# A change to a kernel

A Trainium2 kernel in raw Bass for eight cores. Each change is traced through the code before it is run; then its result is given, and at the end why.

## The inputs

From the reference program:

~~~python
kernel_name = 'mk_prb_d1_jaxref_4096_41db02'
def setup_inputs(seed: int = 0):
    np.random.seed(seed)
    _w = jnp.asarray
    def _L0_attn_setup():
        import math
        import jax, jax.numpy as jnp
        import numpy as np
        IN_F, OUT_F, HID = (4096, 4096, 4096)
        WINDOW, STRIPES = (6, 3)
        def make_sparse_mask(n_in=IN_F, n_out=OUT_F, window=WINDOW, stripes=STRIPES):
            m = np.zeros((n_in, n_out), dtype=np.float32)
            stride = int(math.sqrt(n_in))
            for k in range(stripes):
                ps = stride * k
                for i in range(0, n_in, window):
                    m[ps + i:ps + i + window, i:i + window] = 1.0
            mb = m.astype(bool)
            return jnp.asarray((mb | mb.T).astype(np.float32))
        key = jax.random.key(seed)
        k1, k2, k3, k4 = jax.random.split(key, 4)
        scale = 1.0 / math.sqrt(IN_F)
        x = jax.random.normal(k1, (8, 768, IN_F), dtype=jnp.float32)
        w1 = jax.random.normal(k2, (HID, IN_F), dtype=jnp.float32) * scale
        w2 = jax.random.normal(k3, (OUT_F, HID), dtype=jnp.float32) * scale
        b2 = jax.random.normal(k4, (OUT_F,), dtype=jnp.float32) * scale
        return {'x': x, 'w1': w1, 'w2': w2, 'b2': b2, 'sparse_mask': make_sparse_mask()}
    _L0_attn_in = _L0_attn_setup()
    def _L0_ffn_setup():
        import jax, jax.numpy as jnp
        import numpy as np
        HIDDEN = 4096
        SPARSITY_RATIO = 0.1
        BLOCK_SIZE = max(1, int(HIDDEN * SPARSITY_RATIO * 2))
        def _block_diag_mask(h: int, block_size: int) -> jnp.ndarray:
            idx = jnp.arange(h) // block_size
            return idx[:, None] == idx[None, :]
        key = jax.random.key(seed)
        kx, kw = jax.random.split(key)
        x = jax.random.normal(kx, (8, 2048, HIDDEN), dtype=jnp.float32)
        mask = _block_diag_mask(HIDDEN, BLOCK_SIZE)
        eye = jnp.eye(HIDDEN, dtype=jnp.float32)
        W = eye + 0.1 * jax.random.normal(kw, (HIDDEN, HIDDEN), dtype=jnp.float32)
        W = W * mask.astype(jnp.float32) + eye * (~mask).astype(jnp.float32)
        return {'x': x, 'W': W, 'mask': mask}
    _L0_ffn_in = _L0_ffn_setup()
    _d = {
        "L0_attn_x": _L0_attn_in["x"],
        "L0_attn_w1": _L0_attn_in["w1"],
        "L0_attn_w2": _L0_attn_in["w2"],
        "L0_attn_b2": _L0_attn_in["b2"],
        "L0_attn_sparse_mask": _L0_attn_in["sparse_mask"],
        "L0_ffn_W": _L0_ffn_in["W"],
        "L0_ffn_mask": _L0_ffn_in["mask"],
    }
    _x0 = _d["L0_attn_x"]
    _d["L0_attn_x"] = jax.random.normal(jax.random.fold_in(jax.random.key(seed), 1), (2, 4096, 4096), dtype=_x0.dtype)
    del _x0
    return _d
~~~

## The kernel

This version passes the check below.

~~~python
import numpy as np
import concourse.bass as bass
import concourse.mybir as mybir
from concourse.bass_utils import run_bass_kernel_spmd
from contextlib import ExitStack
F32 = mybir.dt.float32
BF16 = mybir.dt.bfloat16
U8 = mybir.dt.uint8
AF = mybir.ActivationFunctionType
ALU = mybir.AluOpType
AX = mybir.AxisListType
NT = 8192
D = 4096
TS = 512
SC = 32
RC = 64
EPS = 1e-5
NB = 8
EARLY = 6
XS = 8
NQ = 8
NGR = RC // 4
UB = 7
NEGM, EX2E, MSQ, VAR, SD, RSTD, NMR, TOT = 0, 4, 8, 12, 16, 20, 24, 28
def build_program():
    nc = bass.Bass("TRN2", target_bir_lowering=False)
    x_in = nc.dram_tensor("x_in", [RC, 128, D], F32, kind="ExternalInput").ap()
    xres_in = nc.dram_tensor("xres_in", [NT, TS], F32, kind="ExternalInput").ap()
    w1_in = nc.dram_tensor("w1_in", [NB, 128, SC * 512], F32, kind="ExternalInput").ap()
    w2_in = nc.dram_tensor("w2_in", [128, SC * TS], F32, kind="ExternalInput").ap()
    b2_in = nc.dram_tensor("b2_in", [128, TS], F32, kind="ExternalInput").ap()
    sm_in = nc.dram_tensor("sm_in", [D, TS], F32, kind="ExternalInput").ap()
    W_in = nc.dram_tensor("W_in", [128, SC * TS], F32, kind="ExternalInput").ap()
    fm_in = nc.dram_tensor("fm_in", [128, SC * TS], U8, kind="ExternalInput").ap()
    perm_in = nc.dram_tensor("perm_in", [128, 128], F32, kind="ExternalInput").ap()
    diag_in = nc.dram_tensor("diag_in", [128, 96], F32, kind="ExternalInput").ap()
    out_t = nc.dram_tensor("out_t", [NT, TS], F32, kind="ExternalOutput").ap()
    with ExitStack() as es:
        E = es.enter_context
        Ab = E(nc.sbuf_tensor("Ab", [128, SC * TS], BF16))
        WmT = E(nc.sbuf_tensor("WmT", [128, SC * TS], BF16))
        w2T = E(nc.sbuf_tensor("w2T", [128, SC * TS], BF16))
        w1r = E(nc.sbuf_tensor("w1r", [128, 8 * 2048], BF16))
        xi = E(nc.sbuf_tensor("xi", [128, 2 * D], BF16))
        aux = E(nc.sbuf_tensor("aux", [128, 6 * TS], F32))
        acc = E(nc.sbuf_tensor("acc", [128, TS], F32))
        csA = E(nc.sbuf_tensor("csA", [128, TS], F32))
        csW = E(nc.sbuf_tensor("csW", [128, TS], F32))
        b2B = E(nc.sbuf_tensor("b2B", [128, TS], F32))
        ta = E(nc.sbuf_tensor("ta", [128, 2 * TS], F32))
        Tq = E(nc.sbuf_tensor("Tq", [128, 1024], F32))
        S = E(nc.sbuf_tensor("S", [128, 1024], F32))
        yb = E(nc.sbuf_tensor("yb", [128, 6 * TS], F32))
        tb = E(nc.sbuf_tensor("tb", [128, 2 * TS], F32))
        tv = E(nc.sbuf_tensor("tv", [128, 2 * TS], F32))
        perm = E(nc.sbuf_tensor("perm", [128, 128], BF16))
        diag = E(nc.sbuf_tensor("diag", [128, 96], F32))
        ones = E(nc.sbuf_tensor("ones", [128, 128], F32))
        onesb = E(nc.sbuf_tensor("onesb", [128, 128], BF16))
        R = E(nc.sbuf_tensor("R", [128, 32], F32))
        Rr = E(nc.sbuf_tensor("Rr", [128, 32], F32))
        R3 = E(nc.sbuf_tensor("R3", [128, 96], BF16))
        Pd = E(nc.sbuf_tensor("Pd", [128, 96], F32))
        stt = E(nc.sbuf_tensor("stt", [128, 3 * 36], F32))
        ps = [E(nc.psum_tensor(f"ps{i}", [128, 512], F32)) for i in range(8)]
        allsems = []
        def sem(name):
            s = E(nc.semaphore("sm_" + name))
            allsems.append(s)
            return s
        c_ld = [sem(f"c_ld{i}") for i in range(3)]
        w2_ld = [sem(f"w2_ld{i}") for i in range(8)]
        w1_ld = [sem(f"w1_ld{i}") for i in range(8)]
        sm_ld = [sem(f"sm_ld{i}") for i in range(6)]
        x_ld = [sem(f"x_ld{i}") for i in range(XS)]
        W_ld = [sem(f"W_ld{i}") for i in range(3)]
        fm_ld = [sem(f"fm_ld{i}") for i in range(3)]
        xr_ld = [sem(f"xr_ld{i}") for i in range(6)]
        stored = [sem(f"stored{i}") for i in range(6)]
        w1_used = sem("w1_used")
        a_mm = sem("a_mm")
        unit_mm = sem("unit_mm")
        sumw_mm = sem("sumw_mm")
        small_mm = sem("small_mm")
        a_ev = sem("a_ev")
        acc_op = sem("acc_op")
        ones_set = sem("ones_set")
        x_sum = sem("x_sum")
        xsq_read = sem("xsq_read")
        chain = sem("chain")
        r3_set = sem("r3_set")
        var_set = sem("var_set")
        st_set = sem("st_set")
        y_ev = sem("y_ev")
        f_ev = sem("f_ev")
        small_ev = sem("small_ev")
        x_sq = sem("x_sq")
        y_raw = sem("y_raw")
        sumw_ev = sem("sumw_ev")
        sd_set = sem("sd_set")
        prep_a = sem("prep_a")
        prep_b = sem("prep_b")
        prep_v = sem("prep_v")
        gelu_done = sem("gelu_done")
        w_mask = sem("w_mask")
        u_a = sem("u_a")
        u_op = sem("u_op")
        pre_v = sem("pre_v")
        pre_g = sem("pre_g")
        nums = [s.num for s in allsems]
        assert max(nums) - min(nums) + 1 == len(nums), "sems not contiguous"
        nc.gpsimd.sem_clear(range(min(nums), max(nums) + 1))
        nc.all_engine_barrier()
        w2T32 = w2T.ap().rearrange("p (c t) -> p c t", t=TS)
        Ab32 = Ab.ap().rearrange("p (c t) -> p c t", t=TS)
        WmT32 = WmT.ap().rearrange("p (c t) -> p c t", t=TS)
        w1s = w1r.ap().rearrange("p (s d c) -> p s d c", s=8, c=512)
        fms = aux.ap().bitcast(BF16)
        xsq = w1r.ap()[:, 8192:16384].bitcast(F32)
        def xt(j):
            s = j % XS
            if s < 2:
                return xi[:, s * D:(s + 1) * D]
            if s < 4:
                return w1r[:, (s - 2) * D:(s - 1) * D]
            return w2T[:, (s - 4) * D:(s - 3) * D]
        def xc(j, c):
            return xt(j).rearrange("p (h k l) -> p h k l", h=8, l=4)[:, c // 4, :, c % 4]
        def x_count(j):
            return 16 * (j // XS + 1)
        def auxs(k):
            return aux[:, (k % 6) * TS:(k % 6 + 1) * TS]
        def ybs(i):
            return yb[:, (i % 6) * TS:(i % 6 + 1) * TS]
        def two(buf, i):
            return buf[:, (i % 2) * TS:(i % 2 + 1) * TS]
        def st(g, at, n=4):
            return stt[:, (g % 3) * 36 + at:(g % 3) * 36 + at + n]
        def sti(i, at):
            return st(i // 4, at + i % 4, 1)
        pieces = [(b, q) for q in range(8) for b in (0, 1)] + [
            (b, q) for b in range(2, NB) for q in range(8)]
        piece_no = {p: n for n, p in enumerate(pieces)}
        used_at = {n: n + 1 for n in range(64)}
        used_at[14], used_at[13] = 14, 15
        def y_unit(i):
            return i if i < EARLY else 2 * i
        def f_unit(i):
            return EARLY + i if i < EARLY else 2 * i + 1
        def unit_bank(u):
            return ps[u % UB]
        def group_at(i, c):
            for g in range(2, NGR):
                if (i, c) == ((9, 16) if g == 2 else (13, 8) if g == 3 else (4 * g, 24)):
                    return g
            return None
        def group_small(g):
            return 1 + g
        def tensor_program(t):
            def bank_free(u):
                v = u - UB
                if v < 0:
                    t.wait_ge(a_ev, 28 + max(0, u - 3))
                elif v < EARLY:
                    t.wait_ge(y_raw, v + 1)
                elif v < 2 * EARLY:
                    t.wait_ge(f_ev, v - EARLY + 1)
                elif v % 2 == 0:
                    t.wait_ge(y_ev, v // 2 - EARLY + 1)
                else:
                    t.wait_ge(f_ev, v // 2 + 1)
            def y_product(i):
                bank_free(y_unit(i))
                if i == EARLY:
                    t.wait_ge(sumw_ev, 1)
                t.wait_ge(x_ld[i % XS], x_count(i))
                for c in range(SC):
                    if i == 0 and c >= 28:
                        t.wait_ge(a_ev, c + 1)
                    m = t.matmul(unit_bank(y_unit(i))[:, :], xc(i, c),
                                 Ab32[:, c, :], start=(c == 0), stop=(c == SC - 1))
                m.then_inc(unit_mm, 1)
            def f_product(i):
                bank_free(f_unit(i))
                for c in range(SC):
                    m = t.matmul(unit_bank(f_unit(i))[:, :], xc(i, c),
                                 WmT32[:, c, :], start=(c == 0), stop=(c == SC - 1))
                    if group_at(i, c) is not None:
                        group_product(group_at(i, c))
                m.then_inc(unit_mm, 1)
            def w_sum(c):
                if c == 0:
                    bank_free(2 * EARLY)
                m = t.matmul(unit_bank(2 * EARLY)[:, :], onesb[:, :], WmT32[:, c, :],
                             start=(c == 0), stop=(c == SC - 1))
                if c == SC - 1:
                    m.then_inc(sumw_mm, 1)
            def group_product(g):
                t.wait_ge(small_ev, group_small(g))
                t.wait_ge(r3_set, g + 1)
                if g == 0:
                    t.wait_ge(c_ld[2], 16)
                t.matmul(ps[7][:, 0:96], perm[:, :], R3[:, :],
                         start=True, stop=True).then_inc(small_mm, 1)
            for q in range(6):
                for dd in range(4):
                    d = 4 * q + dd
                    for b in (0, 1):
                        n = piece_no[b, q]
                        t.wait_ge(w1_ld[n % 8], 16 * (n // 8 + 1))
                        t.wait_ge(w2_ld[q], 16)
                        for j in range(4):
                            i = t.matmul(ps[b * 4 + j][:, :],
                                         w1s[:, n % 8, dd, j * 128:(j + 1) * 128],
                                         w2T32[:, d, :], start=(d == 0), stop=False)
                        if dd == 3:
                            i.then_inc(w1_used, 1)
            for b in range(NB):
                for q in range(6 if b < 2 else 0, 8):
                    n = piece_no[b, q]
                    t.wait_ge(w1_ld[n % 8], 16 * (n // 8 + 1))
                    t.wait_ge(w2_ld[q], 16)
                    for dd in range(4):
                        d = 4 * q + dd
                        for j in range(4):
                            if d == 0:
                                t.wait_ge(a_ev, 4 * (b - 2) + j + 1)
                            i = t.matmul(ps[(b % 2) * 4 + j][:, :],
                                         w1s[:, n % 8, dd, j * 128:(j + 1) * 128],
                                         w2T32[:, d, :], start=(d == 0), stop=(d == SC - 1))
                            if d == SC - 1:
                                i.then_inc(a_mm, 1)
                            elif dd == 3 and j == 3:
                                i.then_inc(w1_used, 1)
            y_product(0)
            y_product(1)
            t.wait_ge(acc_op, SC)
            t.wait_ge(ones_set, 2)
            t.matmul(ps[7][:, :], ones[:, :], acc[:, :],
                     start=True, stop=True).then_inc(small_mm, 1)
            for i in range(2, EARLY):
                y_product(i)
            group_product(0)
            for c in range(SC):
                if c % 4 == 0:
                    t.wait_ge(w_mask, c // 4 + 1)
                w_sum(c)
                for i in range(EARLY):
                    if c == 0:
                        bank_free(f_unit(i))
                    m = t.matmul(unit_bank(f_unit(i))[:, :], xc(i, c),
                                 WmT32[:, c, :], start=(c == 0), stop=(c == SC - 1))
                    if c == SC - 1:
                        m.then_inc(unit_mm, 1)
                if c == 24:
                    group_product(1)
            for i in range(EARLY, RC):
                y_product(i)
                f_product(i)
        def vector_program(v):
            ops = [0]
            def a_evacuate(k):
                v.wait_ge(a_mm, k + 1)
                v.wait_ge(sm_ld[k % 6], 16 * (k // 6 + 1))
                v.tensor_tensor(Ab32[:, k, :], ps[(k // 4 % 2) * 4 + k % 4][:, :], auxs(k),
                                ALU.mult).then_inc(a_ev, 1)
            def a_accumulate(k):
                v.wait_ge(a_ev, k + 1)
                if k == 0:
                    v.tensor_copy(acc[:, :], Ab32[:, 0, :]).then_inc(acc_op, 1)
                else:
                    v.wait_ge(acc_op, k)
                    v.tensor_tensor(acc[:, :], acc[:, :], Ab32[:, k, :],
                                    ALU.add).then_inc(acc_op, 1)
            def sums(src, dst, read):
                v.tensor_reduce(dst, src.rearrange("p (h k l) -> p k h l", h=8, l=4),
                                AX.XY, ALU.add).then_inc(read, 1)
            def squares_sum(j):
                v.wait_ge(x_sq, j + 1)
                sums(xsq, S[:, 512 + (j % 4) * 128:512 + (j % 4 + 1) * 128], xsq_read)
            def x_sums(j):
                v.wait_ge(x_ld[j % XS], x_count(j))
                sums(xt(j), S[:, (j % 4) * 128:(j % 4 + 1) * 128], x_sum)
            def statistics(j):
                squares_sum(j)
                x_sums(j)
            def step(i):
                ops[0] += 1
                i.then_inc(chain, 1)
            def after():
                v.wait_ge(chain, ops[0])
            def group_first(g):
                v.wait_ge(xsq_read, 4 * g + 4)
                v.wait_ge(x_sum, 4 * g + 4)
                step(v.transpose(Tq[:, :], S[:, :]))
                after()
                step(v.tensor_reduce(R[:, :], Tq.ap().rearrange("p (b k) -> p b k", k=32),
                                     AX.X, ALU.add))
                after()
                R8 = R.ap().rearrange("p (b j) -> p b j", j=4)
                Rr8 = Rr.ap().rearrange("p (b j) -> p b j", j=4)
                R38 = R3.ap().rearrange("p (b x j) -> p b x j", x=3, j=4)
                if g >= 1:
                    v.wait_ge(small_mm, group_small(g - 1) + 1)
                step(v.tensor_copy(R38[:, :, 0, :], R8))
                after()
                step(v.tensor_tensor(Rr8, R8, R38[:, :, 0, :], ALU.subtract))
                after()
                step(v.tensor_copy(R38[:, :, 1, :], Rr8))
                after()
                v.tensor_tensor(R38[:, :, 2, :], Rr8, R38[:, :, 1, :],
                                ALU.subtract).then_inc(r3_set, 1)
            def group_second(g):
                if g == 0:
                    v.wait_ge(c_ld[1], 16)
                v.wait_ge(small_mm, group_small(g) + 1)
                v.tensor_tensor(Pd[:, :], ps[7][:, 0:96], diag[:, :],
                                ALU.mult).then_inc(small_ev, 1)
                v.wait_ge(small_ev, group_small(g) + 1)
                if g >= 3:
                    v.wait_ge(prep_v, 4 * (g - 2))
                    v.wait_ge(prep_b, 4 * (g - 2))
                    v.wait_ge(gelu_done, 4 * (g - 2))
                step(v.tensor_reduce(st(g, TOT, 8), Pd.ap().rearrange("p (b k) -> p b k", k=12),
                                     AX.X, ALU.add))
                after()
                step(v.tensor_scalar(st(g, NEGM), st(g, TOT), -1.0 / D, None, ALU.mult))
                step(v.tensor_scalar(st(g, EX2E), st(g, TOT + 4), 1.0 / D, EPS,
                                     ALU.mult, ALU.add))
                after()
                step(v.tensor_tensor(st(g, MSQ), st(g, NEGM), st(g, NEGM), ALU.mult))
                after()
                v.tensor_tensor(st(g, VAR), st(g, EX2E), st(g, MSQ),
                                ALU.subtract).then_inc(var_set, 1)
                v.wait_ge(sd_set, g + 1)
                step(v.reciprocal(st(g, RSTD), st(g, SD)))
                after()
                v.tensor_tensor(st(g, NMR), st(g, NEGM), st(g, RSTD),
                                ALU.mult).then_inc(st_set, 1)
            def y_evacuate(i):
                v.wait_ge(unit_mm, y_unit(i) + 1)
                v.wait_ge(u_op, i + 1)
                v.tensor_tensor(ybs(i), unit_bank(y_unit(i))[:, :], ybs(i),
                                ALU.add).then_inc(y_ev, 1)
            def f_evacuate(i):
                v.wait_ge(unit_mm, f_unit(i) + 1)
                v.wait_ge(st_set, i // 4 + 1)
                if i < EARLY:
                    v.wait_ge(xr_ld[i % 6], 16)
                else:
                    v.wait_ge(pre_g, i + 1)
                v.scalar_tensor_tensor(auxs(i), unit_bank(f_unit(i))[:, :], sti(i, RSTD),
                                       auxs(i), ALU.mult, ALU.add).then_inc(f_ev, 1)
            v.memset(ones[:, :], 1.0).then_inc(ones_set, 1)
            v.memset(onesb[:, :], 1.0).then_inc(ones_set, 1)
            for b in range(NB):
                for j in range(4):
                    a_evacuate(4 * b + j)
                for j in range(4):
                    a_accumulate(4 * b + j)
            for j in range(4):
                statistics(j)
            group_first(0)
            statistics(4)
            statistics(5)
            group_second(0)
            statistics(6)
            statistics(7)
            group_first(1)
            group_second(1)
            for i in range(EARLY):
                f_evacuate(i)
            y_evacuate(6)
            statistics(8)
            f_evacuate(6)
            y_evacuate(7)
            statistics(9)
            f_evacuate(7)
            statistics(10)
            statistics(11)
            group_first(2)
            for i in range(8, RC):
                j = i + 4
                if i % 4 == 0:
                    if j < RC:
                        squares_sum(j)
                    group_second(i // 4)
                    if j < RC:
                        x_sums(j)
                    y_evacuate(i)
                else:
                    y_evacuate(i)
                    if i % 4 == 1:
                        f_evacuate(i - 1)
                    if j < RC:
                        statistics(j)
                        if j % 4 == 3:
                            group_first(j // 4)
                    f_evacuate(i)
        def scalar_program(s):
            def square(j):
                s.wait_ge(x_ld[j % XS], x_count(j))
                if j == 0:
                    s.wait_ge(a_mm, 32)
                else:
                    s.wait_ge(xsq_read, j)
                s.activation(xsq, xt(j), AF.Square).then_inc(x_sq, 1)
            def raw(i):
                s.wait_ge(unit_mm, i + 1)
                s.activation(ybs(i), unit_bank(i)[:, :], AF.Identity).then_inc(y_raw, 1)
            def root(g):
                s.wait_ge(var_set, g + 1)
                s.activation(st(g, SD), st(g, VAR), AF.Sqrt).then_inc(sd_set, 1)
            def prepare(i):
                s.wait_ge(st_set, i // 4 + 1)
                if i == 0:
                    s.wait_ge(c_ld[0], 16)
                if i < EARLY:
                    if i >= 2:
                        s.wait_ge(u_a, i - 1)
                    s.activation(two(ta, i), csA[:, :], AF.Identity,
                                 scale=sti(i, NEGM)).then_inc(prep_a, 1)
                else:
                    s.wait_ge(pre_g, i - 5)
                    s.activation(ybs(i), csA[:, :], AF.Identity, scale=sti(i, NEGM))
                if i >= 2:
                    s.wait_ge(u_op, i - 1)
                s.activation(two(tb, i), b2B[:, :], AF.Identity,
                             scale=sti(i, SD)).then_inc(prep_b, 1)
                if i >= EARLY:
                    prepare_w(i)
            def prepare_w(i):
                if i == 0:
                    s.wait_ge(sumw_ev, 1)
                if i >= 2:
                    s.wait_ge(pre_v, i - 1)
                s.activation(two(tv, i), csW[:, :], AF.Identity,
                             scale=sti(i, NMR)).then_inc(prep_v, 1)
            def gelu(i):
                if i < EARLY:
                    s.wait_ge(u_op, i + 1)
                else:
                    s.wait_ge(y_ev, i - EARLY + 1)
                s.activation(ybs(i), ybs(i), AF.Gelu, scale=sti(i, RSTD)).then_inc(gelu_done, 1)
            def column_sums_a():
                s.wait_ge(small_mm, 1)
                s.activation(csA[:, :], ps[7][:, :], AF.Identity).then_inc(small_ev, 1)
            def column_sums_w():
                s.wait_ge(sumw_mm, 1)
                s.activation(csW[:, :], unit_bank(2 * EARLY)[:, :],
                             AF.Identity).then_inc(sumw_ev, 1)
            square(0)
            raw(0)
            square(1)
            raw(1)
            column_sums_a()
            square(2)
            raw(2)
            square(3)
            raw(3)
            square(4)
            raw(4)
            square(5)
            raw(5)
            square(6)
            root(0)
            prepare(0)
            prepare(1)
            square(7)
            root(1)
            column_sums_w()
            prepare_w(0)
            prepare_w(1)
            gelu(0)
            gelu(1)
            prepare(2)
            prepare(3)
            prepare_w(2)
            prepare_w(3)
            gelu(2)
            gelu(3)
            prepare(4)
            prepare(5)
            square(8)
            prepare_w(4)
            prepare_w(5)
            gelu(4)
            gelu(5)
            prepare(6)
            gelu(6)
            square(9)
            prepare(7)
            gelu(7)
            square(10)
            square(11)
            square(12)
            for i in range(8, RC):
                if i % 4 == 0:
                    root(i // 4)
                    prepare(i)
                    if i + 5 < RC:
                        square(i + 5)
                    gelu(i)
                    prepare(i + 1)
                else:
                    gelu(i)
                    if i % 4 < 3:
                        prepare(i + 1)
                    if i + 5 < RC:
                        square(i + 5)
        def gpsimd_program(g_):
            def w1_load(n):
                b, q = pieces[n]
                if n >= 8:
                    released(n - 8)
                g_.dma_start(out=w1r[:, (n % 8) * 2048:(n % 8 + 1) * 2048],
                             in_=w1_in[b, :, q * 2048:(q + 1) * 2048]
                             ).then_inc(w1_ld[n % 8], 16)
            def released(n):
                b, q = pieces[n]
                if q == 7:
                    g_.wait_ge(a_mm, 4 * (b + 1))
                else:
                    whole = [m for m in range(64) if pieces[m][1] != 7]
                    order = sorted(whole, key=lambda m: used_at[m])
                    g_.wait_ge(w1_used, order.index(n) + 1)
            def x_load(j):
                if j >= XS:
                    g_.wait_ge(unit_mm, f_unit(j - XS) + 1)
                    g_.wait_ge(x_sum, j - XS + 1)
                    g_.wait_ge(x_sq, j - XS + 1)
                elif j >= 4:
                    g_.wait_ge(a_mm, 32)
                elif j >= 2:
                    released(52 + 2 * j)
                    released(53 + 2 * j)
                g_.dma_start(out=xt(j), in_=x_in[j, :, :]).then_inc(x_ld[j % XS], 16)
            def w_load(q):
                if q < 3:
                    g_.wait_ge(a_ev, 32)
                else:
                    g_.wait_ge(w_mask, q - 2)
                g_.dma_start(out=fms[:, (q % 3) * 2048:(q % 3 + 1) * 2048],
                             in_=fm_in[:, q * 2048:(q + 1) * 2048]
                             ).then_inc(fm_ld[q % 3], 16)
                g_.dma_start(out=WmT[:, q * 2048:(q + 1) * 2048],
                             in_=W_in[:, q * 2048:(q + 1) * 2048]
                             ).then_inc(W_ld[q % 3], 16)
            def mask(q):
                g_.wait_ge(W_ld[q % 3], 16 * (q // 3 + 1))
                g_.wait_ge(fm_ld[q % 3], 16 * (q // 3 + 1))
                w = WmT[:, q * 2048:(q + 1) * 2048]
                g_.tensor_tensor(w, w, fms[:, (q % 3) * 2048:(q % 3 + 1) * 2048],
                                 ALU.mult).then_inc(w_mask, 1)
            def bias(i):
                if i < EARLY:
                    g_.wait_ge(y_raw, i + 1)
                    g_.wait_ge(prep_a, i + 1)
                    g_.tensor_tensor(ybs(i), ybs(i), two(ta, i), ALU.add).then_inc(u_a, 1)
                    g_.wait_ge(u_a, i + 1)
                g_.wait_ge(prep_b, i + 1)
                g_.tensor_tensor(ybs(i), ybs(i), two(tb, i), ALU.add).then_inc(u_op, 1)
            def add_w(i):
                if i < EARLY:
                    g_.wait_ge(f_ev, i + 1)
                else:
                    g_.wait_ge(xr_ld[i % 6], 16 * (i // 6 + 1))
                g_.wait_ge(prep_v, i + 1)
                g_.tensor_tensor(auxs(i), auxs(i), two(tv, i), ALU.add).then_inc(pre_v, 1)
            def add_gelu(i):
                g_.wait_ge(gelu_done, i + 1)
                g_.wait_ge(pre_v, i + 1)
                g_.tensor_tensor(auxs(i), auxs(i), ybs(i), ALU.add).then_inc(pre_g, 1)
            for q in range(8):
                g_.dma_start(out=w2T[:, q * 2048:(q + 1) * 2048],
                             in_=w2_in[:, q * 2048:(q + 1) * 2048]).then_inc(w2_ld[q], 16)
                w1_load(2 * q)
                w1_load(2 * q + 1)
            for n in range(16, 64):
                w1_load(n)
            x_load(0)
            g_.dma_start(out=perm[:, :], in_=perm_in[:, :]).then_inc(c_ld[2], 16)
            for j in range(1, XS):
                x_load(j)
            w_load(0)
            w_load(1)
            w_load(2)
            for q in range(NQ):
                mask(q)
                if q + 3 < NQ:
                    w_load(q + 3)
            for i in range(4):
                bias(i)
            for j in range(8, 8 + EARLY):
                x_load(j)
            for i in range(4):
                add_w(i)
                add_gelu(i)
            bias(4)
            bias(5)
            for i in (4, 5):
                add_w(i)
                add_gelu(i)
            for i in (6, 7):
                bias(i)
                add_w(i)
                add_gelu(i)
                x_load(i + 8)
            for i in range(8, RC):
                if i % 4 == 0:
                    bias(i)
                    add_w(i)
                add_gelu(i)
                if i % 4 < 3:
                    bias(i + 1)
                    add_w(i + 1)
                if i + 8 < RC:
                    x_load(i + 8)
        def sync_program(sy):
            def mask_load(k):
                if k >= 6:
                    sy.wait_ge(a_ev, k - 5)
                sy.dma_start(out=auxs(k), in_=sm_in[k * 128:(k + 1) * 128, :]
                             ).then_inc(sm_ld[k % 6], 16)
            def residual_load(i):
                if i < 6:
                    sy.wait_ge(w_mask, (7, 7, 8, 8, 6, 6)[i])
                else:
                    sy.wait_ge(stored[i % 6], 16 * (i // 6))
                sy.dma_start(out=auxs(i), in_=xres_in[i * 128:(i + 1) * 128, :]
                             ).then_inc(xr_ld[i % 6], 16)
            def store(i):
                if i < EARLY:
                    sy.wait_ge(pre_g, i + 1)
                else:
                    sy.wait_ge(f_ev, i + 1)
                sy.dma_start(out=out_t[i * 128:(i + 1) * 128, :], in_=auxs(i)
                             ).then_inc(stored[i % 6], 16)
            sy.wait_ge(w1_used, 6)
            for k in range(SC):
                mask_load(k)
            sy.dma_start(out=b2B[:, :], in_=b2_in[:, :]).then_inc(c_ld[0], 16)
            sy.dma_start(out=diag[:, :], in_=diag_in[:, :]).then_inc(c_ld[1], 16)
            for i in range(6):
                residual_load(i)
            for i in range(RC):
                store(i)
                if i + 6 < RC:
                    residual_load(i + 6)
            for i in range(6):
                sy.wait_ge(stored[i], 16 * ((RC - 1 - i) // 6 + 1))
        with nc.Block() as block:
            block.tensor(tensor_program)
            block.vector(vector_program)
            block.scalar(scalar_program)
            block.gpsimd(gpsimd_program)
            block.sync(sync_program)
    return nc
def kernel(L0_attn_x, L0_attn_w1, L0_attn_w2, L0_attn_b2, L0_attn_sparse_mask,
           L0_ffn_W, L0_ffn_mask):
    x = np.ascontiguousarray(np.asarray(L0_attn_x, dtype=np.float32)).reshape(NT, D)
    w1 = np.asarray(L0_attn_w1, dtype=np.float32)
    w2 = np.asarray(L0_attn_w2, dtype=np.float32)
    b2 = np.asarray(L0_attn_b2, dtype=np.float32)
    sm = np.asarray(L0_attn_sparse_mask, dtype=np.float32)
    Wf = np.asarray(L0_ffn_W, dtype=np.float32)
    fm = np.asarray(L0_ffn_mask).astype(np.uint8)
    xT = np.ascontiguousarray(x.reshape(RC, 128, 8, 4, 128).transpose(0, 4, 2, 1, 3)
                              ).reshape(RC, 128, D)
    w1T = np.ascontiguousarray(w1.reshape(SC, 128, NB, 512).transpose(2, 1, 0, 3)
                               ).reshape(NB, 128, SC * 512)
    def chunked(rows):
        return np.ascontiguousarray(rows.reshape(TS, SC, 128).transpose(2, 1, 0)
                                    ).reshape(128, SC * TS)
    p = np.arange(128)
    perm = (p[:, None] % 32 == p[None, :] % 32).astype(np.float32)
    diag = (p[:, None] // 32 == np.arange(96)[None, :] % 4).astype(np.float32)
    nc = build_program()
    in_maps = []
    for c in range(8):
        cs = c * TS
        in_maps.append({
            "x_in": xT,
            "xres_in": np.ascontiguousarray(x[:, cs:cs + TS]),
            "w1_in": w1T,
            "w2_in": chunked(w2[cs:cs + TS, :]),
            "b2_in": np.ascontiguousarray(np.broadcast_to(b2[cs:cs + TS], (128, TS))),
            "sm_in": np.ascontiguousarray(sm[:, cs:cs + TS]),
            "W_in": chunked(Wf[cs:cs + TS, :]),
            "fm_in": chunked(fm[cs:cs + TS, :]),
            "perm_in": perm,
            "diag_in": diag,
        })
    res = run_bass_kernel_spmd(nc, in_maps, core_ids=list(range(8)))
    out = np.concatenate([np.asarray(r["out_t"], dtype=np.float32)
                          for r in res.results], axis=1)
    return out.reshape(2, 4096, 4096)
~~~

## The check

Each version is built for the chip and then run in the instruction-level simulator with its race detector on. The run must end, and the outputs must be finite and agree with the reference within bounds. A version can fail by a data race, a semaphore race, a deadlock, NaN or inf, wrong values, a read of memory that it has not written, or a refusal by the build. The simulator fills memory that was never written with NaN and refuses most reads of bytes that still belong to an earlier tile.

## Change 1, to the kernel above

~~~diff
--- before.py
+++ after.py
@@ -56,7 +56,6 @@
         perm = E(nc.sbuf_tensor("perm", [128, 128], BF16))
         diag = E(nc.sbuf_tensor("diag", [128, 96], F32))
         ones = E(nc.sbuf_tensor("ones", [128, 128], F32))
-        onesb = E(nc.sbuf_tensor("onesb", [128, 128], BF16))
         R = E(nc.sbuf_tensor("R", [128, 32], F32))
         Rr = E(nc.sbuf_tensor("Rr", [128, 32], F32))
         R3 = E(nc.sbuf_tensor("R3", [128, 96], BF16))
@@ -80,10 +79,10 @@
         w1_used = sem("w1_used")
         a_mm = sem("a_mm")
         unit_mm = sem("unit_mm")
-        sumw_mm = sem("sumw_mm")
         small_mm = sem("small_mm")
         a_ev = sem("a_ev")
         acc_op = sem("acc_op")
+        accw_op = sem("accw_op")
         ones_set = sem("ones_set")
         x_sum = sem("x_sum")
         xsq_read = sem("xsq_read")
@@ -96,7 +95,6 @@
         small_ev = sem("small_ev")
         x_sq = sem("x_sq")
         y_raw = sem("y_raw")
-        sumw_ev = sem("sumw_ev")
         sd_set = sem("sd_set")
         prep_a = sem("prep_a")
         prep_b = sem("prep_b")
@@ -155,7 +153,7 @@
                     return g
             return None
         def group_small(g):
-            return 1 + g
+            return 1 + g if g < 2 else 2 + g
         def tensor_program(t):
             def bank_free(u):
                 v = u - UB
@@ -171,8 +169,6 @@
                     t.wait_ge(f_ev, v // 2 + 1)
             def y_product(i):
                 bank_free(y_unit(i))
-                if i == EARLY:
-                    t.wait_ge(sumw_ev, 1)
                 t.wait_ge(x_ld[i % XS], x_count(i))
                 for c in range(SC):
                     if i == 0 and c >= 28:
@@ -188,13 +184,6 @@
                     if group_at(i, c) is not None:
                         group_product(group_at(i, c))
                 m.then_inc(unit_mm, 1)
-            def w_sum(c):
-                if c == 0:
-                    bank_free(2 * EARLY)
-                m = t.matmul(unit_bank(2 * EARLY)[:, :], onesb[:, :], WmT32[:, c, :],
-                             start=(c == 0), stop=(c == SC - 1))
-                if c == SC - 1:
-                    m.then_inc(sumw_mm, 1)
             def group_product(g):
                 t.wait_ge(small_ev, group_small(g))
                 t.wait_ge(r3_set, g + 1)
@@ -235,7 +224,7 @@
             y_product(0)
             y_product(1)
             t.wait_ge(acc_op, SC)
-            t.wait_ge(ones_set, 2)
+            t.wait_ge(ones_set, 1)
             t.matmul(ps[7][:, :], ones[:, :], acc[:, :],
                      start=True, stop=True).then_inc(small_mm, 1)
             for i in range(2, EARLY):
@@ -244,7 +233,6 @@
             for c in range(SC):
                 if c % 4 == 0:
                     t.wait_ge(w_mask, c // 4 + 1)
-                w_sum(c)
                 for i in range(EARLY):
                     if c == 0:
                         bank_free(f_unit(i))
@@ -256,6 +244,11 @@
                     group_product(1)
             for i in range(EARLY, RC):
                 y_product(i)
+                if i == 7:
+                    t.wait_ge(accw_op, SC)
+                    t.wait_ge(small_ev, 3)
+                    t.matmul(ps[7][:, :], ones[:, :], acc[:, :],
+                             start=True, stop=True).then_inc(small_mm, 1)
                 f_product(i)
         def vector_program(v):
             ops = [0]
@@ -272,6 +265,15 @@
                     v.wait_ge(acc_op, k)
                     v.tensor_tensor(acc[:, :], acc[:, :], Ab32[:, k, :],
                                     ALU.add).then_inc(acc_op, 1)
+            def w_accumulate(c):
+                v.wait_ge(w_mask, c // 4 + 1)
+                if c == 0:
+                    v.wait_ge(small_mm, 1)
+                    v.tensor_copy(acc[:, :], WmT32[:, 0, :]).then_inc(accw_op, 1)
+                else:
+                    v.wait_ge(accw_op, c)
+                    v.tensor_tensor(acc[:, :], acc[:, :], WmT32[:, c, :],
+                                    ALU.add).then_inc(accw_op, 1)
             def sums(src, dst, read):
                 v.tensor_reduce(dst, src.rearrange("p (h k l) -> p k h l", h=8, l=4),
                                 AX.XY, ALU.add).then_inc(read, 1)
@@ -352,7 +354,6 @@
                 v.scalar_tensor_tensor(auxs(i), unit_bank(f_unit(i))[:, :], sti(i, RSTD),
                                        auxs(i), ALU.mult, ALU.add).then_inc(f_ev, 1)
             v.memset(ones[:, :], 1.0).then_inc(ones_set, 1)
-            v.memset(onesb[:, :], 1.0).then_inc(ones_set, 1)
             for b in range(NB):
                 for j in range(4):
                     a_evacuate(4 * b + j)
@@ -367,11 +368,15 @@
             statistics(6)
             statistics(7)
             group_first(1)
+            for c in range(12):
+                w_accumulate(c)
             group_second(1)
             for i in range(EARLY):
                 f_evacuate(i)
+            for c in range(12, SC):
+                w_accumulate(c)
+            statistics(8)
             y_evacuate(6)
-            statistics(8)
             f_evacuate(6)
             y_evacuate(7)
             statistics(9)
@@ -412,6 +417,10 @@
                 s.wait_ge(var_set, g + 1)
                 s.activation(st(g, SD), st(g, VAR), AF.Sqrt).then_inc(sd_set, 1)
             def prepare(i):
+                prepare_y(i)
+                if i >= EARLY:
+                    prepare_w(i)
+            def prepare_y(i):
                 s.wait_ge(st_set, i // 4 + 1)
                 if i == 0:
                     s.wait_ge(c_ld[0], 16)
@@ -427,11 +436,9 @@
                     s.wait_ge(u_op, i - 1)
                 s.activation(two(tb, i), b2B[:, :], AF.Identity,
                              scale=sti(i, SD)).then_inc(prep_b, 1)
-                if i >= EARLY:
-                    prepare_w(i)
             def prepare_w(i):
                 if i == 0:
-                    s.wait_ge(sumw_ev, 1)
+                    s.wait_ge(small_ev, 4)
                 if i >= 2:
                     s.wait_ge(pre_v, i - 1)
                 s.activation(two(tv, i), csW[:, :], AF.Identity,
@@ -446,9 +453,8 @@
                 s.wait_ge(small_mm, 1)
                 s.activation(csA[:, :], ps[7][:, :], AF.Identity).then_inc(small_ev, 1)
             def column_sums_w():
-                s.wait_ge(sumw_mm, 1)
-                s.activation(csW[:, :], unit_bank(2 * EARLY)[:, :],
-                             AF.Identity).then_inc(sumw_ev, 1)
+                s.wait_ge(small_mm, 4)
+                s.activation(csW[:, :], ps[7][:, :], AF.Identity).then_inc(small_ev, 1)
             square(0)
             raw(0)
             square(1)
@@ -468,28 +474,23 @@
             prepare(1)
             square(7)
             root(1)
-            column_sums_w()
-            prepare_w(0)
-            prepare_w(1)
             gelu(0)
             gelu(1)
-            prepare(2)
-            prepare(3)
-            prepare_w(2)
-            prepare_w(3)
-            gelu(2)
-            gelu(3)
-            prepare(4)
-            prepare(5)
+            for i in (2, 4):
+                prepare(i)
+                prepare(i + 1)
+                gelu(i)
+                gelu(i + 1)
             square(8)
-            prepare_w(4)
-            prepare_w(5)
-            gelu(4)
-            gelu(5)
-            prepare(6)
+            column_sums_w()
+            for i in range(4):
+                prepare_w(i)
+            prepare_y(6)
+            prepare_y(7)
+            square(9)
             gelu(6)
-            square(9)
-            prepare(7)
+            for i in range(4, 8):
+                prepare_w(i)
             gelu(7)
             square(10)
             square(11)
@@ -589,23 +590,20 @@
                 mask(q)
                 if q + 3 < NQ:
                     w_load(q + 3)
-            for i in range(4):
+            for i in range(EARLY):
                 bias(i)
             for j in range(8, 8 + EARLY):
                 x_load(j)
             for i in range(4):
                 add_w(i)
                 add_gelu(i)
-            bias(4)
-            bias(5)
-            for i in (4, 5):
+            bias(6)
+            bias(7)
+            for i in range(4, 8):
                 add_w(i)
                 add_gelu(i)
-            for i in (6, 7):
-                bias(i)
-                add_w(i)
-                add_gelu(i)
-                x_load(i + 8)
+            x_load(14)
+            x_load(15)
             for i in range(8, RC):
                 if i % 4 == 0:
                     bias(i)
~~~

### Trace

1. The hunks, in order.
 - `onesb` goes, with its memset and `w_sum`. `sumw_mm` and `sumw_ev` go; `accw_op` is added.
 - `group_small(g)` becomes 1, 2, then 4, 5, and so on.
 - `y_product(6)` loses its `sumw_ev` wait; `ones_set` is waited at 1.
 - At `i == 7` a `ones`×`acc` matmul writes `ps[7]` and increments `small_mm`.
 - Vector: `w_accumulate` sums `WmT32[:, c, :]` into `acc`, 12 chunks before `group_second(1)` and 20 after the early `f_evacuate`s. `statistics(8)` now precedes `y_evacuate(6)`.
 - Scalar: `prepare` is split. `column_sums_w` reads `ps[7]`; `prepare_w(0..5)` move after `square(8)`.
 - GpSimd: `bias(4)`, `bias(5)`, `bias(6)`, `bias(7)` and `x_load(14)` move.

2. Removed names. `onesb` was used only by `w_sum` and its memset. `sumw_mm` and `sumw_ev` appeared only in lines the diff drops. The memset of `ones` is the only increment of `ones_set`, so `t.wait_ge(ones_set, 1)` covers it, and the second matmul follows on the same engine. No dangling reference remains, and the semaphore list stays contiguous.

3. `small_mm` counts, all from TensorE: 1 A sums, 2 group 0, 3 group 1, 4 W sums, 5 group 2 (at `f_product(9)`, c=16), 6 group 3. `group_second(g)` waits `group_small(g)+1`: 2, 3, 5, 6. `group_first(2)` waits `group_small(1)+1` = 3, the last reader of `R3`; `group_first(3)` waits 5. All match. The last, g=15, waits 18, and the total is 16 groups plus 2, so 18.

4. `small_ev` comes from two engines. Can its increments swap? 1 is `csA`, 2 and 3 are `Pd` of groups 0 and 1, 4 is `csW`, 5 is group 2. The W matmul waits `small_ev` 3 before giving `small_mm` 4, which gates `csW`. `group_product(2)` waits `small_ev` 4 before giving `small_mm` 5, which gates the next `Pd`. Every increment is chained to its predecessor, so no wait can be met by a different increment.

5. Bank `ps[7]`. `unit_bank` uses `u % 7`, so no unit lands there. The W matmul writes after group 1's vector read (`small_ev` 3), ScalarE reads after `small_mm` 4, and group 2 writes after `small_ev` 4. Each has `start=True`, which the Trainium skill's PSUM page says clears the written bits and overwrites. No collision or stale sum follows.

6. `acc` reuse. Could `tensor_copy(acc, WmT32[:, 0])` overwrite `acc` while TensorE reads it? `v.wait_ge(small_mm, 1)` is that matmul's completion, which itself waited `acc_op` 32, covering the prior writes too. Trip c=1 waits `accw_op` 1; c=17 waits 17; c=31 waits 31. The matmul waits `accw_op` 32. The VectorE page warns that same-engine read-after-write needs a semaphore, and these waits supply it.

7. Chunk readiness: `mask(q)` covers 2048 columns, which is chunks 4q..4q+3, and the wait is `c // 4 + 1`. For c=11 that is 3; for c=31 it is 8. `WmT` has no writer after its mask. Operands are bf16 and fp32 in SBUF from partition 0, the same form as `a_accumulate`. The W sum is still over all 4096 rows, through an fp32 product, so values hold.

8. Bank of unit 12, `ps[5]`. With the `sumw_ev` wait gone, is `y_product(6)` protected? `bank_free(12)` has v=5, giving `y_raw` 6, the read of unit 5. The W sum no longer uses that bank. Closed.

9. Deadlock, first part. Masks depend on `a_ev`, `a_mm` and DMA only, so vector's first 12 accumulations (`w_mask` 3) proceed. TensorE's early block needs `w_mask` up to 8, `y_raw` and `a_ev`; its `group_product(1)` at c=24 needs `small_ev` 2 and `r3_set` 2, both given before the accumulations. `group_second(1)` then gets `small_mm` 3. ScalarE stands at `root(1)` and supplies `sd_set` 2.

10. Scalar and GpSimd, units 0 to 5. `gelu(0)` needs `u_op` 1: `bias(0)` needs `prep_a` 1 and `prep_b` 1, already issued. `prepare(2)` needs `u_a` 1 and `u_op` 1; `prepare(5)` needs `u_a` 4 and `u_op` 4. GpSimd runs `bias(0..5)` without any `add_w` between, so these are met, and `bias(5)` needs only `prepare(5)`. Then `x_load(8)` needs `unit_mm` 7, `x_sum` 1, `x_sq` 1; `x_load(13)` needs `unit_mm` 12 and sums 6. All come from the early block and finished statistics.

11. The new cycle risk: `column_sums_w` waits `small_mm` 4, behind `y_product(7)`. `f_product(6)` (u=13) needs `f_ev` 1; `y_product(7)` (u=14) needs `f_ev` 2. Vector gives six `f_ev` from `unit_mm` 7..12, `st_set` 2 and `xr_ld`, none dependent on `csW`. The residual loads 0..5 need only `w_mask`. Then chunks 12..31 give `accw_op` 32. `square(8)` ahead on ScalarE needs `x_load(8)` and `xsq_read` 8, both available. So `csW` is written.

12. After `csW`: `prepare_w(2)` needs `pre_v` 1 from `add_w(0)`, which has `f_ev` 1 and `prep_v` 1. `prepare_w(3)` needs `pre_v` 2. `prepare_y(6)` needs `pre_g` 1 and `u_op` 5; `prepare_y(7)` needs `pre_g` 2 and `u_op` 6; `add_gelu(0)` and `add_gelu(1)` have their gelus. `square(9)` needs `xsq_read` 9, from `statistics(8)`, which now stands before `y_evacuate(6)` on vector. The move is no obstacle: `statistics(8)` needs `square(8)` and `x_load(8)`, and neither needs `y_evacuate(6)`.

13. Units 6 and 7. `bias(6)` follows `add_gelu(3)` and has `prep_b` 7; `y_evacuate(6)` has `u_op` 7 and `unit_mm` 13; `gelu(6)` has `y_ev` 1. Then `prepare_w(4)` and `prepare_w(5)` need `pre_v` 3 and 4. `prepare_w(6)` needs `pre_v` 5 from `add_w(4)`, whose `prep_v` is 5. `add_w(6)` needs `prep_v` 7 and `xr_ld[0]` 32, behind `store(0)`, which waits `pre_g` 1. `add_gelu(6)` gives `pre_g` 7, releasing `f_evacuate(6)`, then `y_evacuate(7)`, then `gelu(7)`. `add_w(7)` needs `prepare_w(7)`, which waits only `pre_v` 6. No loop.

14. Into the steady state. `statistics(9)` uses `square(9)`; `square(10)` follows `gelu(7)`. `group_product(2)` needs `r3_set` 3 and `f_product(9)` needs `y_ev` 1; both precede `group_second(2)` on vector. `x_load(14)` needs `unit_mm` 14 and sums of tile 6, and is used only by `square(14)` at i=9. `prepare(8)` finds `pre_g` 3, `u_op` 7 and `pre_v` 7.

15. Buffer overwrite with the new order. `tb` slots: `prepare_y(6)` waits `u_op` 5, the reader of `tb` by unit 4. `tv`: `prepare_w(i)` waits `pre_v` i-1. `ybs(6)` and `ybs(7)` reuse slots 0 and 1 only after `pre_g` 1 and 2. `bias(6)` reads `ybs(6)` after `prep_b` 7, issued later on ScalarE, a strict FIFO per the TensorE page; that pair and its order are unaltered. `stt` slot 0 is rewritten by group 3 after `prep_v`, `prep_b` and `gelu_done` reach 4, and those still count up in tile order.

16. Weighing: no fault remains. The riskiest access is the reuse of `acc` and `ps[7]` for the W sums, closed by `small_mm` 1, `accw_op` 32, `small_ev` 3 and the renumbered `group_small`. The long wait chain of units 0 to 7 also resolves. The forecast is a pass.

Verdict before the run: it passes the check (chance of passing: 88 in 100).

### Result

The version passed the check. It also gave the right result on a Trainium2 chip.

## Why change 1 passed

A near version deadlocked:

~~~text
DeadlockException: Deadlock detected!
simulate(): machine quiescent with 5 timeline(s) still parked — deadlock:
  Core 0: PL waits for ACT, ACT waits for PL.
  Core 0: PL is stuck at I-8209 (EventSemaphore, just before kernel.py:563): sm_prep_b (Sem172) is 6 and must be >= 7. ACT I-7227 (Activation, kernel.py:437) would add 1, but comes 3 instructions after I-7224, where ACT is stuck; 57 more instructions would add to it.
  Core 0: ACT is stuck at I-7224 (EventSemaphore, just before kernel.py:434): sm_pre_g (Sem179) is 0 and must be >= 1. PL I-8218 (TensorTensor, kernel.py:574) would add 1, but comes 9 instructions after I-8209, where PL is stuck; 63 more instructions would add to it.
[cut]
~~~

From that version to this one:

~~~diff
--- before.py
+++ after.py
@@ -374,8 +374,8 @@
             for i in range(EARLY):
                 f_evacuate(i)
-            y_evacuate(6)
             for c in range(12, SC):
                 w_accumulate(c)
             statistics(8)
+            y_evacuate(6)
             f_evacuate(6)
             y_evacuate(7)
@@ -482,15 +482,15 @@
                 gelu(i)
                 gelu(i + 1)
-            prepare_y(6)
-            gelu(6)
             square(8)
-            prepare_y(7)
-            gelu(7)
             column_sums_w()
             for i in range(4):
                 prepare_w(i)
+            prepare_y(6)
+            prepare_y(7)
             square(9)
+            gelu(6)
             for i in range(4, 8):
                 prepare_w(i)
+            gelu(7)
             square(10)
             square(11)
@@ -595,7 +595,10 @@
             for j in range(8, 8 + EARLY):
                 x_load(j)
+            for i in range(4):
+                add_w(i)
+                add_gelu(i)
             bias(6)
             bias(7)
-            for i in range(8):
+            for i in range(4, 8):
                 add_w(i)
                 add_gelu(i)
~~~

The likeliest break was a wait cycle between ScalarE and GpSimd around unit 6, and the near version's message names both ends. GpSimd was in `bias(6)` at `g_.wait_ge(prep_b, i + 1)`, with 6 against 7; ScalarE was in `prepare_y(6)` at `s.wait_ge(pre_g, i - 5)`, with 0 against 1. There every `add_gelu` followed `bias(6)` and `bias(7)`, while the seventh `prep_b` increment follows that `pre_g` wait.

The passing order puts `add_w(0..3)` and `add_gelu(0..3)` before `bias(6)`. That alone is not enough: `add_w(0)` waits `prep_v` 1, so at least `prepare_w(0)` also had to precede `prepare_y(6)`. It needs `column_sums_w`, hence `small_mm` 4 and `accw_op` 32, so chunks 12..31 had to precede `y_evacuate(6)`, which waits `u_op` 7 from `bias(6)`. The last two requirements follow from the code; a version with only some of these moves was not run.

The deciding rule comes from the code and the message: each engine's program stops at an unmet wait, so an increment must not stand behind a wait that depends on it. The sums themselves are kept by `small_mm` 1 before `acc` is reused and `small_ev` 3 before `ps[7]` is.

The trace in hindsight. The forecast was right. Steps 11 and 12 decided it, following `accw_op` 32 to `small_mm` 4, `csW`, `pre_v` and `pre_g`.

False words, none deciding:
- Step 1, "`prepare_w(0..5)` move after `square(8)`": 4 and 5 already stood after it; 0..3 moved.
- Step 9, "`a_ev`, `a_mm` and DMA only": GpSimd's earlier loads also wait `w1_used`, and later mask loads wait `w_mask`.
- Step 10, "`bias(5)` needs only `prepare(5)`": it also waits `y_raw` 6, from `raw(5)`.
- Step 14, "used only by `square(14)`": `x_sums(14)`, `y_product(14)` and `f_product(14)` read that tile too.

Step 15 leaned on ScalarE's FIFO for an `ybs(6)` write that has no increment; the checker reported no race there.

To carry over. When a reduction moves to another engine and its consumers are reordered, follow each moved wait through all engines' program orders back to its increment, checking that no increment stands behind a wait that needs it.
